# A change to a kernel

A Trainium2 kernel in raw Bass. Each change is traced through the code before it is run; then its result is given, and at the end why.

## The inputs

From the reference program:

~~~python
kernel_name = 'mk_xattn_ffn_d1_seqx_r8_c86f24'
~~~

The reference program's inputs, by name, type and shape:

~~~text
x: float32 [16, 128, 256]
ctx_1024: float32 [16, 128, 128]
fside_BxSx2_0: float32 [16, 128, 2]
L0_xattn_Wq: float32 [256, 256]
L0_xattn_Wkv: float32 [128, 512]
L0_xattn_Wout: float32 [256, 256]
L0_xattn_bout: float32 [256]
L0_ffn_gate_w: float32 [256, 8]
L0_ffn_gate_b: float32 [8]
L0_ffn_w1: float32 [8, 256, 1024]
L0_ffn_b1: float32 [8, 1024]
L0_ffn_w2: float32 [8, 1024, 256]
L0_ffn_b2: float32 [8, 256]
~~~

## The kernel

This version passes the check below. Parts that the changes do not touch are left out, as marked.

~~~python
from contextlib import ExitStack
import math
import numpy as np
import concourse.bass as bass
from concourse import mybir
F32 = mybir.dt.float32
F16 = mybir.dt.float16
I32 = mybir.dt.int32
ALU = mybir.AluOpType
ACT = mybir.ActivationFunctionType
AX = mybir.AxisListType
P = 128
B = 16
D = 256
DC = D // P
CD = 128
H = 32
HD = D // H
SLOT = 32
ROWT = P // SLOT
HG = H // ROWT
UNITS = 8
UH = H // UNITS
VW = SLOT
HALF = UNITS // 2
FIRST = 4
NPB = 2
E = 8
F = 1024
FC = F // P
EPS = 1e-5
QS = 64.0
XS = 64.0
WS = 256.0
MROW = 3 * HD
EXP_SCALE = 1.0 / (QS * QS * math.sqrt(HD))
TWO_PI = 2.0 * math.pi
TILES = 2 * B + E - 1
RSQRT_OPS = 15
CHAIN2 = 11
RSQRT_MAGIC = float(0x5F3759DF)
def count(b, per, k=None):
    return b * per + (per if k is None else k)
def rsqrt(eng, var, y, t, ti, done, base):
    n = [0]
    def chain(ins):
        n[0] += 1
        ins.then_inc(done, 1)
        eng.wait_ge(done, base + n[0])
    chain(eng.tensor_scalar(t[:, 0], var, EPS, None, ALU.add))
    chain(eng.tensor_copy(t[:, 1], t[:, 0].bitcast(I32)))
# ... lines 52 to 59 left out
def build(nc, x, ctx_in, pos, wq, wkv, wout, bout, gate_w, gate_b, w1, b1, w2, b2, out):
    with ExitStack() as ctx:
        def sb(name, shape, dt):
            return ctx.enter_context(nc.sbuf_tensor(name, shape, dt))
        x1 = sb("x1", [P, B * D], F32)
        logits = sb("logits", [P, B, E], F32)
        w1h = sb("w1h", [P, E * DC * F], F16)
        w1l = sb("w1l", [P, E * DC * F], F16)
        w2h = sb("w2h", [P, E * FC * D], F16)
        w2l = sb("w2l", [P, E * FC * D], F16)
        ident = sb("ident", [P, P], F32)
        ident16 = sb("ident16", [P, P], F16)
        x2_dram = nc.dram_tensor("x2_dram", (B * P, 2 * D), F16, kind="Internal").ap()
        y_dram = nc.dram_tensor("y_dram", (2 * B * P + TILES * P, D), F32, kind="Internal").ap()
        attention(nc, x, ctx_in, pos, wq, wkv, wout, bout, gate_w, gate_b, w1, w2,
                  x1, logits, w1h, w1l, w2h, w2l, ident, ident16, x2_dram)
        experts(nc, b1, b2, out, x1, logits, w1h, w1l, w2h, w2l, ident, ident16, x2_dram, y_dram)
def attention(nc, x, ctx_in, pos, wq, wkv, wout, bout, gate_w, gate_b, w1, w2,
              x1, logits, w1h, w1l, w2h, w2l, ident, ident16, x2_dram):
    w1_chunks = w1.rearrange("e (k p) f -> (e k) p f", p=P)
    w2_chunks = w2.rearrange("e (h c p) d -> (e h) p c d", p=P, h=2)
    with ExitStack() as ctx:
        def sb(name, shape, dt):
            return ctx.enter_context(nc.sbuf_tensor(name, shape, dt))
        def bank(name, shape, dt):
            return ctx.enter_context(nc.psum_tensor(name, shape, dt))
        def sem(name):
            return ctx.enter_context(nc.semaphore(name))
# ... lines 88 to 125 left out
        x2 = sb("x2", [P, 2, 2 * D], F16)
# ... lines 127 to 137 left out
        tk_16 = s_bank[0][:, :].bitcast(F16)
        tq2_16 = s_bank[1][:, :].bitcast(F16)
        names = """consts_ready setup_v setup_a setup_p x_loaded x_rest_loaded pos_loaded small_loaded
        w1_loaded w2_loaded tables_ready slots_ready stats1_ready
        pe_xT pe_qk pe_v pe_tk pe_tq1 pe_tq2 pe_s pe_st pe_av pe_oT pe_attnT pe_out pe_x2T pe_gate
        act_xT act_qk act_v act_tk act_x1 act_hi act_exp act_o act_attnT act_x2hi act_x2T act_w
        dve_ws dve_max dve_m dve_tq1 dve_tq2 dve_rec dve_norm dve_x1 dve_bn dve_stats dve_gate
        dve_xhat pool_xb pool_mul pool_rope pool_lo dve_chain dve_x2 pool_x2lo pool_w""".split()
        sems = {n: sem(n) for n in names}
        (consts_ready, setup_v, setup_a, setup_p, x_loaded, x_rest_loaded, pos_loaded, small_loaded,
         w1_loaded, w2_loaded, tables_ready, slots_ready, stats1_ready,
         pe_xT, pe_qk, pe_v, pe_tk, pe_tq1, pe_tq2, pe_s, pe_st, pe_av, pe_oT, pe_attnT, pe_out, pe_x2T, pe_gate,
         act_xT, act_qk, act_v, act_tk, act_x1, act_hi, act_exp, act_o, act_attnT, act_x2hi, act_x2T, act_w,
         dve_ws, dve_max, dve_m, dve_tq1, dve_tq2, dve_rec, dve_norm, dve_x1, dve_bn, dve_stats, dve_gate,
         dve_xhat, pool_xb, pool_mul, pool_rope, pool_lo, dve_chain, dve_x2, pool_x2lo, pool_w) = [sems[n] for n in names]
        ctx_loaded = [sem(f"ctx_loaded{i}") for i in range(2)]
        x2_stored = [sem(f"x2_stored{i}") for i in range(2)]
        def paired(b, par):
            return 8 * b + (16 if par == 0 else 8)
        def run_steps(eng, step):
            for s in range(-2, 4):
                step(s, s % 2)
            with eng.Fori(2, B // 2 - 2) as pair:
                step(2 * pair, 0)
                step(2 * pair + 1, 1)
            for s in range(B - 4, B + 3):
                step(s, s % 2)
        def has(b):
            return not isinstance(b, int) or 0 <= b < B
        def peeled(s):
            return isinstance(s, int)
        block = ctx.enter_context(nc.Block())
        @block.sync
        def _(sp):
            sp.dma_start(pos_sb[:], pos.rearrange("b p c -> p b c")).then_inc(pos_loaded, 16)
            x1_by_batch = x1[:, :].rearrange("p (b d) -> p b d", b=B)
            x_by_batch = x.rearrange("b p d -> p b d")
            sp.dma_start(x1_by_batch[:, 0:FIRST], x_by_batch[:, 0:FIRST]).then_inc(x_loaded, 16)
            for i in range(2):
                sp.dma_start(ctx_sb[:, i, :], ctx_in[i]).then_inc(ctx_loaded[i], 16)
            sp.dma_start(wq_sb[:], wq.rearrange("(c p) n -> p c n", p=P)).then_inc(small_loaded, 16)
            sp.dma_start(wkv_sb[:], wkv).then_inc(small_loaded, 16)
            sp.dma_start(x1_by_batch[:, FIRST:B], x_by_batch[:, FIRST:B]).then_inc(x_rest_loaded, 16)
            wout_heads = wout.rearrange("(a i j d) n -> a j i d n", a=2, i=UH, d=HD)
            for u in range(UNITS):
                sp.dma_start(wout_sb[(u % HALF) * SLOT:(u % HALF + 1) * SLOT, u // HALF, :],
                             wout_heads[u % 2, u // 2]).then_inc(small_loaded, 16)
            sp.dma_start(gw_sb[:], gate_w.rearrange("(c p) n -> p c n", p=P)).then_inc(small_loaded, 16)
            sp.dma_start(bout_bc[:], bout.rearrange("(a d) -> a d", a=1).to_broadcast([P, D])).then_inc(small_loaded, 16)
            sp.dma_start(gb_bc[:], gate_b.rearrange("(a d) -> a d", a=1).to_broadcast([P, E])).then_inc(small_loaded, 16)
            def step(s, par):
                c = s + 4
                if has(c):
                    sp.wait_ge(pe_xT, count(s + 2, 1))
                    sp.dma_start(ctx_sb[:, par, :], ctx_in[c] if peeled(s) else ctx_in[bass.ds(c, 1)].rearrange("a p c -> (a p) c")).then_inc(ctx_loaded[par], 16)
                if has(s + 1):
                    if has(s):
                        sp.wait_ge(act_w, count(s, 2))
                        sp.wait_ge(pool_w, count(s, 2))
                    c = s + 1
                    one = w1_chunks[c] if peeled(s) else w1_chunks[bass.ds(c, 1)].rearrange("a p f -> (a p) f")
                    two = w2_chunks[c] if peeled(s) else w2_chunks[bass.ds(c, 1)].rearrange("a p c d -> (a p) c d")
                    sp.dma_start(w1_stage[:], one).then_inc(w1_loaded, 16)
                    sp.dma_start(w2_stage[:].rearrange("p (c d) -> p c d", d=D), two).then_inc(w2_loaded, 16)
                b = s - 2
                if has(b):
                    sp.wait_ge(pool_x2lo, count(b, 1))
                    sp.dma_start(x2_dram[bass.ds(b * P, P), :], x2[:, par, :]).then_inc(x2_stored[par], 16)
            run_steps(sp, step)
            for i in range(2):
                sp.wait_ge(x2_stored[i], 16 * (B // 2))
        @block.gpsimd
        def _(pool):
            pool.memset(ident[:], 0.0).then_inc(setup_p, 1)
            pool.wait_ge(setup_p, 1)
            pool.affine_select(out=ident[:], in_=ident[:], compare_op=ALU.not_equal, fill=1.0, base=0,
                               pattern=[[-1, P]], channel_multiplier=1).then_inc(setup_p, 1)
            pool.wait_ge(setup_p, 2)
            pool.tensor_copy(ident16[:], ident[:]).then_inc(consts_ready, 1)
            pool.memset(qx[0][:], 0.0)
            pool.memset(qx[1][:], 0.0)
# ... lines 219 to 221 left out
            pool.wait_ge(setup_p, 3)
            pool.memset(kx[:, :, MROW], QS).then_inc(slots_ready, 1)
            def alone():
                pool.wait_ge(consts_ready, 1)
            def add_bias(b):
                pool.wait_ge(dve_xhat, count(b, 1))
                alone()
                xb = x1[:, bass.ds(b * D, D)]
                pool.tensor_tensor(xb, xb, bout_bc[:], ALU.add).then_inc(pool_xb, 1)
            def step(s, par):
                b = s + 1
                if has(b):
                    pool.wait_ge(act_hi, count(b, 1))
                    q4 = qx[1 - par][:].rearrange("p h (k d) -> p h k d", d=HD)
                    k4 = kx[:].rearrange("p h (k d) -> p h k d", d=HD)
                    pool.tensor_tensor(q4[:, :, 2, :], qk[:, 0, :].rearrange("p (h d) -> p h d", d=HD), q4[:, :, 0, :],
                                       ALU.subtract)
                    pool.tensor_tensor(k4[:, :, 1, :], qk[:, 1, :].rearrange("p (h d) -> p h d", d=HD), k4[:, :, 0, :],
                                       ALU.subtract).then_inc(pool_lo, 1)
                if has(s):
                    pool.wait_ge(act_w, count(s, 2, 1))
                    alone()
                    pool.tensor_tensor(w1l[:, bass.ds(s * F, F)], w1_stage[:], w1h[:, bass.ds(s * F, F)],
                                       ALU.subtract).then_inc(pool_w, 1)
                    pool.wait_ge(act_w, count(s, 2))
                    alone()
                    pool.tensor_tensor(w2l[:, bass.ds(s * F, F)], w2_stage[:], w2h[:, bass.ds(s * F, F)],
                                       ALU.subtract).then_inc(pool_w, 1)
                b = s + 2
                if has(b):
                    pool.wait_ge(act_qk, count(b, 1))
                    if peeled(b) and b == 0:
                        pool.wait_ge(tables_ready, 1)
                    for i, (dst, table) in enumerate(((qks, sin8), (qk, cos8))):
                        for j in range(2):
                            tab = table[:, bass.ds(b * HD, HD)].rearrange("p (a d) -> p a d", a=1).to_broadcast([P, H, HD])
                            pool.tensor_tensor(dst[:, j, :].rearrange("p (h d) -> p h d", d=HD),
                                               qk[:, j, :].rearrange("p (h d) -> p h d", d=HD), tab, ALU.mult).then_inc(pool_mul, 1)
                    pool.wait_ge(pool_mul, count(b, 4))
                    pairs_c = qk[:].rearrange("p i (n e) -> p (i n) e", e=2)
                    pairs_s = qks[:].rearrange("p i (n e) -> p (i n) e", e=2)
                    pool.tensor_tensor(pairs_c[:, :, 0], pairs_c[:, :, 0], pairs_s[:, :, 1], ALU.add)
                    pool.tensor_tensor(pairs_c[:, :, 1], pairs_c[:, :, 1], pairs_s[:, :, 0], ALU.add).then_inc(pool_rope, 1)
                b = s - 2
                if has(b):
                    pool.wait_ge(act_x2hi, count(b, 1))
                    pool.tensor_tensor(x2[:, par, D:2 * D], x2f[:], x2[:, par, 0:D],
                                       ALU.subtract).then_inc(pool_x2lo, 1)
                if has(s + 2):
                    add_bias(s + 2)
# ... lines 272 to 282 left out
            def split_weights(s, k):
                stage, hi, ready = ((w1_stage, w1h, 1), (w2_stage, w2h, 2))[k]
                act.wait_ge(dve_ws, count(s, 2, ready))
                act.copy(hi[:, bass.ds(s * F, F)], stage[:]).then_inc(act_w, 1)
# ... lines 287 to 369 left out
            def chain(ins):
                n[0] += 1
                ins.then_inc(setup_v, 1)
                dve.wait_ge(setup_v, n[0])
# ... lines 374 to 406 left out
            def normalize(b):
                dve.tensor_scalar(xhat[:], x1[:, bass.ds(b * D, D)], mv1[:, bass.ds(b * 2, 1)], rs1[:, bass.ds(b, 1)],
                                  ALU.subtract, ALU.mult).then_inc(dve_xhat, 1)
# ... lines 410 to 503 left out
            def pack_T(dst, src, done):
                for g in range(HG):
                    last = pe.transpose(dst[:, g * P:(g + 1) * P],
                                        src[:, g * ROWT:(g + 1) * ROWT, :].rearrange("p h d -> p (h d)"), ident16[:])
                last.then_inc(done, 1)
# ... lines 509 to 630 left out
                    pe.wait_ge(dve_m, count(s, 1))
                    pack_T(tq2_16, qx[par], pe_tq2)
            run_steps(pe, step)
def experts(nc, b1, b2, out, x1, logits, w1h, w1l, w2h, w2l, ident, ident16, x2_dram, y_dram):
    with ExitStack() as ctx:
        def sb(name, shape, dt):
            return ctx.enter_context(nc.sbuf_tensor(name, shape, dt))
        def bank(name, shape, dt):
            return ctx.enter_context(nc.psum_tensor(name, shape, dt))
        def sem(name):
            return ctx.enter_context(nc.semaphore(name))
        LAP = 6
        KT = 16
# ... lines 644 to 648 left out
        iota_f = sb("iota_f", [P, P], F32)
        mark_i = sb("mark_i", [P, B], I32)
        marks = sb("marks", [P, 2, B], F32)
        pad_i = sb("pad_i", [P, TILES], I32)
        tile_first_i = sb("tile_first_i", [P, TILES], I32)
        tile_first = sb("tile_first", [P, TILES], F32)
        pad_rows = sb("pad_rows", [P, TILES], F32)
        b1_rows = sb("b1_rows", [E * FC, P], F32)
        b1T = sb("b1T", [P, E * FC], F32)
        b2_bc = sb("b2_bc", [P, E * D], F32)
# ... lines 659 to 666 left out
        top1 = sb("top1", [P, B], F32)
        top2 = sb("top2", [P, B], F32)
        norm = sb("norm", [P, B], F32)
        weight = [sb(f"weight{i}", [P, B], F32) for i in range(2)]
        slot_f = sb("slot_f", [P, 2, B], F32)
        slot_i = sb("slot_i", [P, 2, B], I32)
        place_i = sb("place_i", [P, 2, B], I32)
# ... lines 674 to 676 left out
        place_hot = sb("place_hot", [P, 2, B, P], F16)
# ... lines 678 to 688 left out
        slot_mark = sb("slot_mark", [P, TILES], F32)
        slot_token = sb("slot_token", [P, TILES], F32)
        slot_row = sb("slot_row", [P, TILES], F32)
        slot_pad = sb("slot_pad", [P, TILES], F32)
        token_ids = sb("token_ids", [P, TILES], I32)
        row_ids = sb("row_ids", [P, TILES], I32)
        spare = sb("spare", [P, 1], F32)
        tile_tokens = [sb(f"tile_tokens{i}", [P, 1], I32) for i in range(2)]
        tile_rows = [sb(f"tile_rows{i}", [P, 1], I32) for i in range(2)]
        xg = [sb(f"xg{i}", [P, 2 * D], F16) for i in range(2)]
        xgT = [sb(f"xgT{i}", [P, 2 * DC, P], F16) for i in range(2)]
        h = [sb(f"h{i}", [P, FC * P], F32) for i in range(2)]
        hh = [sb(f"hh{i}", [P, FC * P], F16) for i in range(2)]
        hl = [sb(f"hl{i}", [P, FC * P], F16) for i in range(2)]
        y = [sb(f"y{i}", [P, D], F32) for i in range(2)]
        QB = B // 4
        yq = [place_hot[:].rearrange("p k b q -> p (k b q)").bitcast(F32).rearrange("p (k b d) -> p k b d", k=2, b=QB),
              sb("yq1", [P, 2, QB, D], F32)]
        h_bank = [bank(f"h_bank{i}", [P, 512], F32) for i in range(4)]
        x_bank = bank("x_bank", [P, 1024], F16)
        y_bank = [bank(f"y_bank{i}", [P, 512], F32) for i in range(2)]
        r_bank = bank("r_bank", [P, 512], F32)
        names = """consts ranks_in loaded shifted exp_ready routed ranks_ready tile_eq_ready b1_ready
        tile_hot_ready place_hot_ready marks_in ids_ready pe_b1 table_ready pool_hot pool_tokens pool_rows
        pe_x pe_h pe_y dve_x dve_hi dve_lo dve_y act_h combined stored""".split()
        sems = {n: sem("e_" + n) for n in names}
        (consts, ranks_in, loaded, shifted, exp_ready, routed, ranks_ready, tile_eq_ready, b1_ready,
         tile_hot_ready, place_hot_ready, marks_in, ids_ready, pe_b1, table_ready, pool_hot, pool_tokens, pool_rows,
         pe_x, pe_h, pe_y, dve_x, dve_hi, dve_lo, dve_y, act_h, combined, stored) = [sems[n] for n in names]
        x_gathered = [sem(f"x_gathered{i}") for i in range(2)]
        y_scattered = [sem(f"y_scattered{i}") for i in range(2)]
        y_loaded = [sem(f"y_loaded{i}") for i in range(2)]
        CONSTS = 13
        def shared(i, par):
            return 8 * i + (16 if par == 0 else 8)
        def within(i):
            return not isinstance(i, int) or 0 <= i < TILES
        def run_tiles(eng, step, engine=None, table=None, most=0):
            def numbers(i, n):
                if table is None:
                    return [None] * n
                _, values = nc.values_load_multi_w_load_instructions(
                    table[0:1, bass.ds(i, n)], engines=[engine], min_val=0, max_val=most,
                    skip_runtime_bounds_check_because="the tables hold a count of experts, from 0 and cut at E-1, times a size")
                return list(values)
            at = [None] * 3 + numbers(0, LAP + 1)
            for i in range(-3, LAP):
                step(i, i % 2, at[i + 3:i + 5])
            with eng.Fori(1, (TILES - 3) // LAP) as lap:
                at = numbers(LAP * lap, LAP + 1)
                for i in range(LAP):
                    step(LAP * lap + i, i % 2, at[i:i + 2])
            at = numbers(TILES - 3, 4)
            for i in range(3):
                step(TILES - 3 + i, (TILES - 3 + i) % 2, at[i:i + 2])
        def bc(ap, shape, at):
            s = {1: "p (a n) -> p a n", 2: "p (n a) -> p n a"}[at]
            return ap.rearrange(s, a=1).to_broadcast(shape)
        block = ctx.enter_context(nc.Block())
        @block.sync
        def _(sp):
            sp.dma_start(b1_rows[:], b1.rearrange("e (c p) -> (e c) p", p=P)).then_inc(loaded, 16)
            sp.dma_start(b2_bc[:], b2.rearrange("(a e) d -> a (e d)", a=1).to_broadcast([P, E * D])).then_inc(loaded, 16)
            for i in range(2):
                sp.wait_ge(y_scattered[i], 16 * ((TILES + 1 - i) // 2))
            rows = y_dram[0:2 * B * P, :].rearrange("(k b p) d -> k p b d", k=2, p=P)
            for q in range(B // QB):
                if q >= 2:
                    sp.wait_ge(combined, (q - 1) * QB)
                for k in range(2):
                    sp.dma_start(yq[q % 2][:, k], rows[k, :, q * QB:(q + 1) * QB]).then_inc(y_loaded[q % 2], 16)
        @block.gpsimd
        def _(pool):
            pool.memset(ones[:], 1.0).then_inc(consts, 1)
            pool.iota(iota_i[:], pattern=[[1, P]], base=0, channel_multiplier=0).then_inc(consts, 1)
            pool.iota(mark_i[:], pattern=[[P, B]], base=1, channel_multiplier=1).then_inc(consts, 1)
            pool.iota(pad_i[:], pattern=[[P, TILES]], base=2 * B * P, channel_multiplier=1).then_inc(consts, 1)
            pool.iota(tile_first_i[:], pattern=[[P, TILES]], base=0, channel_multiplier=0).then_inc(consts, 1)
            pool.memset(lower[:], 1.0).then_inc(consts, 1)
            pool.wait_ge(consts, 6)
            pool.affine_select(out=below[:], in_=ones[:], compare_op=ALU.is_gt, fill=0.0, base=0,
                               pattern=[[1, P]], channel_multiplier=-1).then_inc(consts, 1)
            pool.affine_select(out=lower[:], in_=lower[:], compare_op=ALU.is_gt, fill=0.0, base=0,
                               pattern=[[1, E], [-1, E]], channel_multiplier=0).then_inc(consts, 1)
            pool.tensor_copy(iota_f[:], iota_i[:]).then_inc(consts, 1)
            pool.tensor_copy(iota_16[:], iota_i[:]).then_inc(consts, 1)
            pool.tensor_copy(pad_rows[:], pad_i[:]).then_inc(consts, 1)
            pool.tensor_copy(tile_first[:], tile_first_i[:]).then_inc(consts, 1)
            pool.tensor_copy(marks[:, 0, :], mark_i[:]).then_inc(consts, 1)
            pool.wait_ge(consts, CONSTS)
            pool.tensor_scalar(marks[:, 1, :], marks[:, 0, :], -1.0, None, ALU.mult).then_inc(pool_hot, 1)
            pool.wait_ge(pool_hot, 1)
            for k in range(2):
                pool.wait_ge(tile_eq_ready, k + 1)
                pool.tensor_tensor(tile_hot[:, k], tile_hot[:, k], bc(marks[:, k, :], [P, B, TILES], 2), ALU.mult).then_inc(tile_hot_ready, 1)
            def column(dst, ids, i, done):
                pool.wait_ge(consts, CONSTS)
                pool.tensor_copy(dst[:], ids[:, bass.ds(i, 1)]).then_inc(done, 1)
                pool.wait_ge(done, i + 1)
                if not isinstance(i, int):
                    pool.tensor_tensor(spare[:], ones[:, 0:1], ones[:, 0:1], ALU.mult)
            pool.wait_ge(ids_ready, 1)
            def step(i, par, _):
                if within(i + 3):
                    t = i + 3
                    tp = 1 - par
                    if not isinstance(i, int) or t >= 2:
                        pool.wait_ge(pe_x, t - 1)
                    column(tile_tokens[tp], token_ids, t, pool_tokens)
                    pool.indirect_dma_start(out=xg[tp][:], out_offset=None, in_=x2_dram,
                                            in_offset=bass.IndirectOffsetOnAxis(ap=tile_tokens[tp][:], axis=0)).then_inc(x_gathered[tp], 16)
                if within(i):
                    if not isinstance(i, int) or i >= 2:
                        pool.wait_ge(y_scattered[par], shared(i - 2, par))
                    pool.wait_ge(dve_y, i + 1)
                    column(tile_rows[par], row_ids, i, pool_rows)
                    pool.indirect_dma_start(out=y_dram, out_offset=bass.IndirectOffsetOnAxis(ap=tile_rows[par][:], axis=0),
                                            in_=y[par][:], in_offset=None).then_inc(y_scattered[par], 16)
            run_tiles(pool, step)
        @block.scalar
        def _(act):
            act.wait_ge(shifted, 1)
            act.activation(prob[:], prob[:], ACT.Exp).then_inc(exp_ready, 1)
            act.wait_ge(table_ready, 3)
            act.wait_ge(b1_ready, 1)
            def step(i, par, at):
                if not within(i + 1):
                    return
                t = i + 1
                for k in range(2):
                    act.wait_ge(pe_h, count(t, 2, k + 1))
                    if not isinstance(t, int) or t >= 2:
                        act.wait_ge(dve_lo, count(t - 2, 2, k + 1))
                    for c in range(4):
                        f = 4 * k + c
                        last = act.activation(h[1 - par][:, f * P:(f + 1) * P], h_bank[2 * (1 - par) + k][:, c * P:(c + 1) * P],
                                              ACT.Gelu_apprx_tanh, bias=b1T[:, bass.ds(at[1] + f, 1)], scale=1.0 / (XS * WS))
                    last.then_inc(act_h, 1)
            run_tiles(act, step, mybir.EngineType.Activation, b1_at, (E - 1) * FC)
            for b in range(B):
                act.wait_ge(combined, b + 1)
                act.dma_start(out[b], x1[:, b * D:(b + 1) * D]).then_inc(stored, 16)
            act.wait_ge(stored, 16 * B)
        @block.vector
        def _(dve):
            n = [0]
            def chain(ins):
                n[0] += 1
                ins.then_inc(routed, 1)
                dve.wait_ge(routed, n[0])
            full = [P, B, E]
            chain(dve.tensor_reduce(top[:], logits[:], AX.X, ALU.max))
            dve.tensor_tensor(prob[:], logits[:], bc(top[:], full, 2), ALU.subtract).then_inc(shifted, 1)
            dve.wait_ge(exp_ready, 1)
            chain(dve.tensor_reduce(norm[:], prob[:], AX.X, ALU.add))
            chain(dve.reciprocal(norm[:], norm[:]))
            chain(dve.tensor_tensor(prob[:], prob[:], bc(norm[:], full, 2), ALU.mult))
            dve.wait_ge(consts, CONSTS)
            experts_iota = iota_f[:, 0:E].rearrange("p (a e) -> p a e", a=1).to_broadcast(full)
            def best(p, value, mask):
# ... lines 849 to 856 left out
            dve.tensor_tensor(chosen[:], first[:], second[:], ALU.add).then_inc(ranks_in, 1)
            chain(dve.tensor_tensor(norm[:], top1[:], top2[:], ALU.add))
            chain(dve.reciprocal(norm[:], norm[:]))
            dve.tensor_tensor(weight[0][:], top1[:], norm[:], ALU.mult)
            chain(dve.tensor_tensor(weight[1][:], top2[:], norm[:], ALU.mult))
            dve.wait_ge(ranks_ready, 1)
            ranks = r_bank[:, 0:P].rearrange("p (b e) -> p b e", e=E)
            thresholds = iota_f[:, 0:KT].rearrange("p (a k) -> p a k", a=1).to_broadcast([P, E, KT])
# ... lines 865 to 882 left out
            for k in range(2):
                dve.tensor_tensor(tile_hot[:, k], columns, bc(tile_start[:, k, :], by_tile, 2), ALU.is_equal).then_inc(tile_eq_ready, 1)
            for k in range(2):
                for b in range(B):
                    dve.tensor_scalar(place_hot[:, k, b, :], iota_16[:], place[:, k, b:b + 1], None,
                                      ALU.is_equal).then_inc(place_hot_ready, 1)
            dve.wait_ge(pe_b1, 1)
            dve.tensor_copy(b1T[:], h_bank[0][:, 0:E * FC]).then_inc(b1_ready, 1)
            dve.wait_ge(marks_in, 1)
            chain(dve.tensor_copy(slot_mark[:], y_bank[1][:, 0:TILES]))
            dve.tensor_scalar(slot_row[:], slot_mark[:], 0.0, float(B * P), ALU.is_lt, ALU.mult)
            dve.scalar_tensor_tensor(slot_pad[:], slot_mark[:], 0.0, pad_rows[:], ALU.is_equal, ALU.mult)
            chain(dve.scalar_tensor_tensor(slot_token[:], slot_mark[:], -1.0, slot_mark[:], ALU.mult, ALU.max))
            chain(dve.tensor_scalar(slot_token[:], slot_token[:], 1.0, -1.0, ALU.max, ALU.add))
            dve.tensor_copy(token_ids[:], slot_token[:])
            chain(dve.tensor_tensor(slot_row[:], slot_row[:], slot_token[:], ALU.add))
            chain(dve.tensor_tensor(slot_row[:], slot_row[:], slot_pad[:], ALU.add))
            dve.tensor_copy(row_ids[:], slot_row[:]).then_inc(ids_ready, 1)
            chain(dve.tensor_tensor(ends[:], starts[:], tiles[:], ALU.add))
            chain(dve.tensor_tensor(past[:], ends[0:1, :].rearrange("p (a e) -> p a e", a=1).to_broadcast([1, TILES + 1, E]),
                                    iota_f[0:1, 0:TILES + 1].rearrange("p (t a) -> p t a", a=1).to_broadcast([1, TILES + 1, E]), ALU.is_le))
            chain(dve.tensor_reduce(tile_f[:], past[:], AX.X, ALU.add))
            for at, size in ((w_at, DC * F), (b1_at, FC), (b2_at, D)):
                dve.tensor_scalar(at[:], tile_f[:], float(E - 1), float(size), ALU.min, ALU.mult).then_inc(table_ready, 1)
            dve.wait_ge(loaded, 32)
            dve.wait_ge(table_ready, 3)
            def step(i, par, at):
                def split(t, tp, k):
                    half = slice(k * 512, (k + 1) * 512)
                    dve.wait_ge(act_h, count(t, 2, k + 1))
                    if k == 0 and (not isinstance(t, int) or t >= 2):
                        dve.wait_ge(pe_y, t - 1)
                    dve.tensor_scalar(hh[tp][:, half], h[tp][:, half], XS, None, ALU.mult).then_inc(dve_hi, 1)
                    dve.wait_ge(dve_hi, count(t, 2, k + 1))
                    dve.scalar_tensor_tensor(hl[tp][:, half], h[tp][:, half], XS, hh[tp][:, half],
                                             ALU.mult, ALU.subtract).then_inc(dve_lo, 1)
                if within(i):
                    split(i, par, 1)
                if within(i + 2):
                    t = i + 2
                    dve.wait_ge(pe_x, t + 1)
                    if not isinstance(t, int) or t >= 2:
                        dve.wait_ge(pe_h, count(t - 2, 2))
                    dve.tensor_copy(xgT[par][:], x_bank[:, 0:2 * D].rearrange("p (c t) -> p c t", t=P)).then_inc(dve_x, 1)
                if within(i + 1):
                    split(i + 1, 1 - par, 0)
                if within(i):
                    dve.wait_ge(pe_y, i + 1)
                    if not isinstance(i, int) or i >= 2:
                        dve.wait_ge(y_scattered[par], shared(i - 2, par))
                    dve.scalar_tensor_tensor(y[par][:], y_bank[par][:, 0:D], 1.0 / (XS * WS), b2_bc[:, bass.ds(at[0], D)],
                                             ALU.mult, ALU.add).then_inc(dve_y, 1)
            run_tiles(dve, step, mybir.EngineType.DVE, b2_at, (E - 1) * D)
            for b in range(B):
                q, j = divmod(b, QB)
                xb = x1[:, b * D:(b + 1) * D]
                if j == 0:
                    dve.wait_ge(y_loaded[q % 2], 32 * (q // 2 + 1))
                chain(dve.scalar_tensor_tensor(xb, yq[q % 2][:, 0, j], weight[0][:, b:b + 1], xb, ALU.mult, ALU.add))
                dve.scalar_tensor_tensor(xb, yq[q % 2][:, 1, j], weight[1][:, b:b + 1], xb, ALU.mult, ALU.add).then_inc(combined, 1)
        @block.tensor
        def _(pe):
            pe.wait_ge(loaded, 32)
            pe.transpose(h_bank[0][:, 0:E * FC], b1_rows[:], ident[0:E * FC, 0:E * FC]).then_inc(pe_b1, 1)
            pe.wait_ge(consts, CONSTS)
            pe.wait_ge(ranks_in, 1)
            flat = chosen[:].rearrange("p b e -> p (b e)")
            pe.matmul(r_bank[:, 0:P], below[:], flat, start=True, stop=False)
            for b in range(B - 1):
                after = bc(chosen[:, b, :], [P, B - 1 - b, E], 1)
                pe.matmul(r_bank[:, (b + 1) * E:P].rearrange("p (b e) -> p b e", e=E), ones[:], after, start=False, stop=(b == B - 2))
            for b in range(B):
                last = pe.matmul(r_bank[:, P:P + E], ones[:], chosen[:, b, :], start=(b == 0), stop=(b == B - 1))
            last.then_inc(ranks_ready, 1)
            for k in range(2):
                pe.wait_ge(tile_hot_ready, k + 1)
                for b in range(B):
                    pe.wait_ge(place_hot_ready, k * B + b + 1)
                    last = pe.matmul(y_bank[1][:, 0:TILES], place_hot[:, k, b, :], tile_hot[:, k, b, :],
                                     start=(k == 0 and b == 0), stop=(k == 1 and b == B - 1))
            last.then_inc(marks_in, 1)
            pe.wait_ge(ids_ready, 1)
            pe.wait_ge(b1_ready, 1)
            pe.wait_ge(table_ready, 3)
            def step(i, par, at):
                t, tp = i + 1, 1 - par
                if within(t):
                    pe.wait_ge(dve_x, t + 1)
                for f in range(FC):
                    k, c = divmod(f, 4)
                    if within(t):
                        if c == 0 and (not isinstance(t, int) or t >= 2):
                            pe.wait_ge(act_h, count(t - 2, 2, k + 1))
                        terms = [(w, x, d) for d in range(DC) for w, x in ((w1h, 0), (w1h, DC), (w1l, 0))]
                        for m, (w, x, d) in enumerate(terms):
                            last = pe.matmul(h_bank[2 * tp + k][:, c * P:(c + 1) * P],
                                             w[:, bass.ds(at[1] + (d * F + f * P), P)], xgT[tp][:, x + d, :],
                                             start=(m == 0), stop=(m == len(terms) - 1))
                        if c == 3:
                            last.then_inc(pe_h, 1)
                    if f == 3 and within(i + 2):
                        pe.wait_ge(x_gathered[par], shared(i + 2, par))
                        if not isinstance(i, int) or i + 2 >= 1:
                            pe.wait_ge(dve_x, i + 2)
                        for n in range(2 * DC):
                            last = pe.transpose(x_bank[:, n * P:(n + 1) * P], xg[par][:, n * P:(n + 1) * P], ident16[:])
                        last.then_inc(pe_x, 1)
                    if within(i):
                        if f == 0 and (not isinstance(i, int) or i >= 2):
                            pe.wait_ge(dve_y, i - 1)
                        if c == 0:
                            pe.wait_ge(dve_lo, count(i, 2, k + 1))
                        for m, (a, w) in enumerate(((hh, w2h), (hl, w2h), (hh, w2l))):
                            last = pe.matmul(y_bank[par][:, 0:D], a[par][:, f * P:(f + 1) * P],
                                             w[:, bass.ds(at[0] + f * D, D)],
                                             start=(f == 0 and m == 0), stop=(f == FC - 1 and m == 2))
                if within(i):
                    last.then_inc(pe_y, 1)
            run_tiles(pe, step, mybir.EngineType.PE, w_at, (E - 1) * DC * F)
_INS = ['x', 'ctx_1024', 'fside_BxSx2_0', 'L0_xattn_Wq', 'L0_xattn_Wkv', 'L0_xattn_Wout', 'L0_xattn_bout',
        'L0_ffn_gate_w', 'L0_ffn_gate_b', 'L0_ffn_w1', 'L0_ffn_b1', 'L0_ffn_w2', 'L0_ffn_b2']
_OUTS = [((16, 128, 256), 'float32')]
def kernel(**inputs):
# ... lines 1006 to 1011 left out
    for name in _INS:
        a = _np.ascontiguousarray(inputs[name])
        arrays[f"in_{name}_dram"] = a
        args.append(nc.dram_tensor(f"in_{name}_dram", a.shape, _mybir.dt.from_np(a.dtype), kind="ExternalInput").ap())
    for i, (shape, dtype) in enumerate(_OUTS):
        dt = _mybir.dt.from_np(_np.dtype(dtype))
        args.append(nc.dram_tensor(f"out_{i}_dram", shape, dt, kind="ExternalOutput").ap())
# ... lines 1019 to 1023 left out
~~~

## The check

Each version is built for the chip and then run in the instruction-level simulator with its race detector on. The run must end, and the outputs must be finite and agree with the reference within bounds. A version can fail by a data race, a semaphore race, a deadlock, NaN or inf, wrong values, a read of memory that it has not written, or a refusal by the build. The simulator fills memory that was never written with NaN and refuses most reads of bytes that still belong to an earlier tile.

## Change 1, to the kernel above

~~~diff
--- before.py
+++ after.py
@@ -35,6 +35,7 @@
 MROW = 3 * HD
 EXP_SCALE = 1.0 / (QS * QS * math.sqrt(HD))
 TWO_PI = 2.0 * math.pi
+ROW = 2 * D + 4
 TILES = 2 * B + E - 1
 RSQRT_OPS = 15
 CHAIN2 = 11
@@ -69,13 +70,13 @@
         w2l = sb("w2l", [P, E * FC * D], F16)
         ident = sb("ident", [P, P], F32)
         ident16 = sb("ident16", [P, P], F16)
-        x2_dram = nc.dram_tensor("x2_dram", (B * P, 2 * D), F16, kind="Internal").ap()
-        y_dram = nc.dram_tensor("y_dram", (2 * B * P + TILES * P, D), F32, kind="Internal").ap()
+        x2_dram = nc.dram_tensor("x2_dram", (B * P, ROW), F16, kind="Internal").ap()
+        sum_dram = nc.dram_tensor("sum_dram", (B * P + P, D), F32, kind="Internal").ap()
         attention(nc, x, ctx_in, pos, wq, wkv, wout, bout, gate_w, gate_b, w1, w2,
-                  x1, logits, w1h, w1l, w2h, w2l, ident, ident16, x2_dram)
-        experts(nc, b1, b2, out, x1, logits, w1h, w1l, w2h, w2l, ident, ident16, x2_dram, y_dram)
+                  x1, logits, w1h, w1l, w2h, w2l, ident, ident16, x2_dram, sum_dram)
+        experts(nc, b1, b2, out, x1, logits, w1h, w1l, w2h, w2l, ident, ident16, x2_dram, sum_dram)
 def attention(nc, x, ctx_in, pos, wq, wkv, wout, bout, gate_w, gate_b, w1, w2,
-              x1, logits, w1h, w1l, w2h, w2l, ident, ident16, x2_dram):
+              x1, logits, w1h, w1l, w2h, w2l, ident, ident16, x2_dram, sum_dram):
     w1_chunks = w1.rearrange("e (k p) f -> (e k) p f", p=P)
     w2_chunks = w2.rearrange("e (h c p) d -> (e h) p c d", p=P, h=2)
     with ExitStack() as ctx:
@@ -138,14 +139,14 @@
         tk_16 = s_bank[0][:, :].bitcast(F16)
         tq2_16 = s_bank[1][:, :].bitcast(F16)
         names = """consts_ready setup_v setup_a setup_p x_loaded x_rest_loaded pos_loaded small_loaded
-        w1_loaded w2_loaded tables_ready slots_ready stats1_ready
+        w1_loaded w2_loaded tables_ready slots_ready stats1_ready sum_stored
         pe_xT pe_qk pe_v pe_tk pe_tq1 pe_tq2 pe_s pe_st pe_av pe_oT pe_attnT pe_out pe_x2T pe_gate
         act_xT act_qk act_v act_tk act_x1 act_hi act_exp act_o act_attnT act_x2hi act_x2T act_w
         dve_ws dve_max dve_m dve_tq1 dve_tq2 dve_rec dve_norm dve_x1 dve_bn dve_stats dve_gate
         dve_xhat pool_xb pool_mul pool_rope pool_lo dve_chain dve_x2 pool_x2lo pool_w""".split()
         sems = {n: sem(n) for n in names}
         (consts_ready, setup_v, setup_a, setup_p, x_loaded, x_rest_loaded, pos_loaded, small_loaded,
-         w1_loaded, w2_loaded, tables_ready, slots_ready, stats1_ready,
+         w1_loaded, w2_loaded, tables_ready, slots_ready, stats1_ready, sum_stored,
          pe_xT, pe_qk, pe_v, pe_tk, pe_tq1, pe_tq2, pe_s, pe_st, pe_av, pe_oT, pe_attnT, pe_out, pe_x2T, pe_gate,
          act_xT, act_qk, act_v, act_tk, act_x1, act_hi, act_exp, act_o, act_attnT, act_x2hi, act_x2T, act_w,
          dve_ws, dve_max, dve_m, dve_tq1, dve_tq2, dve_rec, dve_norm, dve_x1, dve_bn, dve_stats, dve_gate,
@@ -202,10 +203,14 @@
                 b = s - 2
                 if has(b):
                     sp.wait_ge(pool_x2lo, count(b, 1))
-                    sp.dma_start(x2_dram[bass.ds(b * P, P), :], x2[:, par, :]).then_inc(x2_stored[par], 16)
+                    sp.dma_start(x2_dram[bass.ds(b * P, P), 0:2 * D], x2[:, par, :]).then_inc(x2_stored[par], 16)
+                    sp.wait_ge(act_x1, count(b, 1))
+                    sp.dma_start(sum_dram[bass.ds(b * P, P), :], x1[:, bass.ds(b * D, D)]).then_inc(sum_stored, 16)
             run_steps(sp, step)
+            sp.dma_start(sum_dram[B * P:(B + 1) * P, :], x1[:, 0:D]).then_inc(sum_stored, 16)
             for i in range(2):
                 sp.wait_ge(x2_stored[i], 16 * (B // 2))
+            sp.wait_ge(sum_stored, 16 * (B + 1))
         @block.gpsimd
         def _(pool):
             pool.memset(ident[:], 0.0).then_inc(setup_p, 1)
@@ -631,7 +636,7 @@
                     pe.wait_ge(dve_m, count(s, 1))
                     pack_T(tq2_16, qx[par], pe_tq2)
             run_steps(pe, step)
-def experts(nc, b1, b2, out, x1, logits, w1h, w1l, w2h, w2l, ident, ident16, x2_dram, y_dram):
+def experts(nc, b1, b2, out, x1, logits, w1h, w1l, w2h, w2l, ident, ident16, x2_dram, sum_dram):
     with ExitStack() as ctx:
         def sb(name, shape, dt):
             return ctx.enter_context(nc.sbuf_tensor(name, shape, dt))
@@ -649,10 +654,10 @@
         iota_f = sb("iota_f", [P, P], F32)
         mark_i = sb("mark_i", [P, B], I32)
         marks = sb("marks", [P, 2, B], F32)
-        pad_i = sb("pad_i", [P, TILES], I32)
+        pad_i = sb("pad_i", [P, 1], I32)
         tile_first_i = sb("tile_first_i", [P, TILES], I32)
         tile_first = sb("tile_first", [P, TILES], F32)
-        pad_rows = sb("pad_rows", [P, TILES], F32)
+        pad_row = sb("pad_row", [P, 1], F32)
         b1_rows = sb("b1_rows", [E * FC, P], F32)
         b1T = sb("b1T", [P, E * FC], F32)
         b2_bc = sb("b2_bc", [P, E * D], F32)
@@ -667,7 +672,7 @@
         top1 = sb("top1", [P, B], F32)
         top2 = sb("top2", [P, B], F32)
         norm = sb("norm", [P, B], F32)
-        weight = [sb(f"weight{i}", [P, B], F32) for i in range(2)]
+        weights = sb("weights", [P, B, 2], F32)
         slot_f = sb("slot_f", [P, 2, B], F32)
         slot_i = sb("slot_i", [P, 2, B], I32)
         place_i = sb("place_i", [P, 2, B], I32)
@@ -690,34 +695,32 @@
         slot_token = sb("slot_token", [P, TILES], F32)
         slot_row = sb("slot_row", [P, TILES], F32)
         slot_pad = sb("slot_pad", [P, TILES], F32)
+        is_choice = [sb(f"is_choice{i}", [P, TILES], F32) for i in range(2)]
+        slot_weight = sb("slot_weight", [P, TILES], F32)
         token_ids = sb("token_ids", [P, TILES], I32)
         row_ids = sb("row_ids", [P, TILES], I32)
         spare = sb("spare", [P, 1], F32)
         tile_tokens = [sb(f"tile_tokens{i}", [P, 1], I32) for i in range(2)]
         tile_rows = [sb(f"tile_rows{i}", [P, 1], I32) for i in range(2)]
-        xg = [sb(f"xg{i}", [P, 2 * D], F16) for i in range(2)]
+        xg = [sb(f"xg{i}", [P, ROW], F16) for i in range(2)]
         xgT = [sb(f"xgT{i}", [P, 2 * DC, P], F16) for i in range(2)]
         h = [sb(f"h{i}", [P, FC * P], F32) for i in range(2)]
         hh = [sb(f"hh{i}", [P, FC * P], F16) for i in range(2)]
         hl = [sb(f"hl{i}", [P, FC * P], F16) for i in range(2)]
         y = [sb(f"y{i}", [P, D], F32) for i in range(2)]
-        QB = B // 4
-        yq = [place_hot[:].rearrange("p k b q -> p (k b q)").bitcast(F32).rearrange("p (k b d) -> p k b d", k=2, b=QB),
-              sb("yq1", [P, 2, QB, D], F32)]
         h_bank = [bank(f"h_bank{i}", [P, 512], F32) for i in range(4)]
         x_bank = bank("x_bank", [P, 1024], F16)
         y_bank = [bank(f"y_bank{i}", [P, 512], F32) for i in range(2)]
         r_bank = bank("r_bank", [P, 512], F32)
         names = """consts ranks_in loaded shifted exp_ready routed ranks_ready tile_eq_ready b1_ready
         tile_hot_ready place_hot_ready marks_in ids_ready pe_b1 table_ready pool_hot pool_tokens pool_rows
-        pe_x pe_h pe_y dve_x dve_hi dve_lo dve_y act_h combined stored""".split()
+        pe_x pe_h pe_y dve_x dve_weight dve_hi dve_lo dve_yb dve_y act_h weights_ready weights_stored stored""".split()
         sems = {n: sem("e_" + n) for n in names}
         (consts, ranks_in, loaded, shifted, exp_ready, routed, ranks_ready, tile_eq_ready, b1_ready,
          tile_hot_ready, place_hot_ready, marks_in, ids_ready, pe_b1, table_ready, pool_hot, pool_tokens, pool_rows,
-         pe_x, pe_h, pe_y, dve_x, dve_hi, dve_lo, dve_y, act_h, combined, stored) = [sems[n] for n in names]
+         pe_x, pe_h, pe_y, dve_x, dve_weight, dve_hi, dve_lo, dve_yb, dve_y, act_h, weights_ready, weights_stored, stored) = [sems[n] for n in names]
         x_gathered = [sem(f"x_gathered{i}") for i in range(2)]
         y_scattered = [sem(f"y_scattered{i}") for i in range(2)]
-        y_loaded = [sem(f"y_loaded{i}") for i in range(2)]
         CONSTS = 13
         def shared(i, par):
             return 8 * i + (16 if par == 0 else 8)
@@ -744,25 +747,28 @@
         def bc(ap, shape, at):
             s = {1: "p (a n) -> p a n", 2: "p (n a) -> p n a"}[at]
             return ap.rearrange(s, a=1).to_broadcast(shape)
+        PARTS = 4
+        out_rows = out.rearrange("b p d -> (b p) d")
         block = ctx.enter_context(nc.Block())
         @block.sync
         def _(sp):
             sp.dma_start(b1_rows[:], b1.rearrange("e (c p) -> (e c) p", p=P)).then_inc(loaded, 16)
             sp.dma_start(b2_bc[:], b2.rearrange("(a e) d -> a (e d)", a=1).to_broadcast([P, E * D])).then_inc(loaded, 16)
+            sp.wait_ge(weights_ready, 1)
+            sp.dma_start(x2_dram[:, 2 * D:ROW].rearrange("(b p) c -> p b c", p=P),
+                         weights[:].rearrange("p b k -> p (b k)").bitcast(F16).rearrange("p (b c) -> p b c", b=B)).then_inc(weights_stored, 16)
             for i in range(2):
                 sp.wait_ge(y_scattered[i], 16 * ((TILES + 1 - i) // 2))
-            rows = y_dram[0:2 * B * P, :].rearrange("(k b p) d -> k p b d", k=2, p=P)
-            for q in range(B // QB):
-                if q >= 2:
-                    sp.wait_ge(combined, (q - 1) * QB)
-                for k in range(2):
-                    sp.dma_start(yq[q % 2][:, k], rows[k, :, q * QB:(q + 1) * QB]).then_inc(y_loaded[q % 2], 16)
+            rows = B * P // PARTS
+            for i in range(PARTS):
+                sp.dma_start(out_rows[i * rows:(i + 1) * rows, :], sum_dram[i * rows:(i + 1) * rows, :]).then_inc(stored, 16)
+            sp.wait_ge(stored, 16 * PARTS)
         @block.gpsimd
         def _(pool):
             pool.memset(ones[:], 1.0).then_inc(consts, 1)
             pool.iota(iota_i[:], pattern=[[1, P]], base=0, channel_multiplier=0).then_inc(consts, 1)
             pool.iota(mark_i[:], pattern=[[P, B]], base=1, channel_multiplier=1).then_inc(consts, 1)
-            pool.iota(pad_i[:], pattern=[[P, TILES]], base=2 * B * P, channel_multiplier=1).then_inc(consts, 1)
+            pool.iota(pad_i[:], pattern=[[0, 1]], base=B * P, channel_multiplier=1).then_inc(consts, 1)
             pool.iota(tile_first_i[:], pattern=[[P, TILES]], base=0, channel_multiplier=0).then_inc(consts, 1)
             pool.memset(lower[:], 1.0).then_inc(consts, 1)
             pool.wait_ge(consts, 6)
@@ -772,7 +778,7 @@
                                pattern=[[1, E], [-1, E]], channel_multiplier=0).then_inc(consts, 1)
             pool.tensor_copy(iota_f[:], iota_i[:]).then_inc(consts, 1)
             pool.tensor_copy(iota_16[:], iota_i[:]).then_inc(consts, 1)
-            pool.tensor_copy(pad_rows[:], pad_i[:]).then_inc(consts, 1)
+            pool.tensor_copy(pad_row[:], pad_i[:]).then_inc(consts, 1)
             pool.tensor_copy(tile_first[:], tile_first_i[:]).then_inc(consts, 1)
             pool.tensor_copy(marks[:, 0, :], mark_i[:]).then_inc(consts, 1)
             pool.wait_ge(consts, CONSTS)
@@ -788,22 +794,25 @@
                 if not isinstance(i, int):
                     pool.tensor_tensor(spare[:], ones[:, 0:1], ones[:, 0:1], ALU.mult)
             pool.wait_ge(ids_ready, 1)
+            pool.wait_ge(weights_stored, 16)
             def step(i, par, _):
                 if within(i + 3):
                     t = i + 3
                     tp = 1 - par
                     if not isinstance(i, int) or t >= 2:
-                        pool.wait_ge(pe_x, t - 1)
+                        pool.wait_ge(dve_weight, count(t - 2, 2))
                     column(tile_tokens[tp], token_ids, t, pool_tokens)
                     pool.indirect_dma_start(out=xg[tp][:], out_offset=None, in_=x2_dram,
                                             in_offset=bass.IndirectOffsetOnAxis(ap=tile_tokens[tp][:], axis=0)).then_inc(x_gathered[tp], 16)
                 if within(i):
                     if not isinstance(i, int) or i >= 2:
                         pool.wait_ge(y_scattered[par], shared(i - 2, par))
+                    if not isinstance(i, int) or i >= 1:
+                        pool.wait_ge(y_scattered[1 - par], shared(i - 1, 1 - par))
                     pool.wait_ge(dve_y, i + 1)
                     column(tile_rows[par], row_ids, i, pool_rows)
-                    pool.indirect_dma_start(out=y_dram, out_offset=bass.IndirectOffsetOnAxis(ap=tile_rows[par][:], axis=0),
-                                            in_=y[par][:], in_offset=None).then_inc(y_scattered[par], 16)
+                    pool.indirect_dma_start(out=sum_dram, out_offset=bass.IndirectOffsetOnAxis(ap=tile_rows[par][:], axis=0),
+                                            in_=y[par][:], in_offset=None, compute_op=ALU.add).then_inc(y_scattered[par], 16)
             run_tiles(pool, step)
         @block.scalar
         def _(act):
@@ -825,10 +834,6 @@
                                               ACT.Gelu_apprx_tanh, bias=b1T[:, bass.ds(at[1] + f, 1)], scale=1.0 / (XS * WS))
                     last.then_inc(act_h, 1)
             run_tiles(act, step, mybir.EngineType.Activation, b1_at, (E - 1) * FC)
-            for b in range(B):
-                act.wait_ge(combined, b + 1)
-                act.dma_start(out[b], x1[:, b * D:(b + 1) * D]).then_inc(stored, 16)
-            act.wait_ge(stored, 16 * B)
         @block.vector
         def _(dve):
             n = [0]
@@ -857,8 +862,8 @@
             dve.tensor_tensor(chosen[:], first[:], second[:], ALU.add).then_inc(ranks_in, 1)
             chain(dve.tensor_tensor(norm[:], top1[:], top2[:], ALU.add))
             chain(dve.reciprocal(norm[:], norm[:]))
-            dve.tensor_tensor(weight[0][:], top1[:], norm[:], ALU.mult)
-            chain(dve.tensor_tensor(weight[1][:], top2[:], norm[:], ALU.mult))
+            dve.tensor_tensor(weights[:, :, 0], top1[:], norm[:], ALU.mult)
+            dve.tensor_tensor(weights[:, :, 1], top2[:], norm[:], ALU.mult).then_inc(weights_ready, 1)
             dve.wait_ge(ranks_ready, 1)
             ranks = r_bank[:, 0:P].rearrange("p (b e) -> p b e", e=E)
             thresholds = iota_f[:, 0:KT].rearrange("p (a k) -> p a k", a=1).to_broadcast([P, E, KT])
@@ -890,14 +895,14 @@
             dve.tensor_copy(b1T[:], h_bank[0][:, 0:E * FC]).then_inc(b1_ready, 1)
             dve.wait_ge(marks_in, 1)
             chain(dve.tensor_copy(slot_mark[:], y_bank[1][:, 0:TILES]))
-            dve.tensor_scalar(slot_row[:], slot_mark[:], 0.0, float(B * P), ALU.is_lt, ALU.mult)
-            dve.scalar_tensor_tensor(slot_pad[:], slot_mark[:], 0.0, pad_rows[:], ALU.is_equal, ALU.mult)
+            dve.scalar_tensor_tensor(slot_pad[:], slot_mark[:], 0.0, pad_row[:].to_broadcast([P, TILES]), ALU.is_equal, ALU.mult)
             chain(dve.scalar_tensor_tensor(slot_token[:], slot_mark[:], -1.0, slot_mark[:], ALU.mult, ALU.max))
             chain(dve.tensor_scalar(slot_token[:], slot_token[:], 1.0, -1.0, ALU.max, ALU.add))
-            dve.tensor_copy(token_ids[:], slot_token[:])
-            chain(dve.tensor_tensor(slot_row[:], slot_row[:], slot_token[:], ALU.add))
-            chain(dve.tensor_tensor(slot_row[:], slot_row[:], slot_pad[:], ALU.add))
-            dve.tensor_copy(row_ids[:], slot_row[:]).then_inc(ids_ready, 1)
+            dve.tensor_copy(token_ids[:], slot_token[:]).then_inc(ids_ready, 1)
+            chain(dve.tensor_tensor(slot_row[:], slot_token[:], slot_pad[:], ALU.add))
+            dve.tensor_copy(row_ids[:], slot_row[:])
+            dve.tensor_scalar(is_choice[0][:], slot_mark[:], 0.0, None, ALU.is_gt)
+            chain(dve.tensor_scalar(is_choice[1][:], slot_mark[:], 0.0, None, ALU.is_lt))
             chain(dve.tensor_tensor(ends[:], starts[:], tiles[:], ALU.add))
             chain(dve.tensor_tensor(past[:], ends[0:1, :].rearrange("p (a e) -> p a e", a=1).to_broadcast([1, TILES + 1, E]),
                                     iota_f[0:1, 0:TILES + 1].rearrange("p (t a) -> p t a", a=1).to_broadcast([1, TILES + 1, E]), ALU.is_le))
@@ -924,6 +929,11 @@
                     if not isinstance(t, int) or t >= 2:
                         dve.wait_ge(pe_h, count(t - 2, 2))
                     dve.tensor_copy(xgT[par][:], x_bank[:, 0:2 * D].rearrange("p (c t) -> p c t", t=P)).then_inc(dve_x, 1)
+                    pair = xg[par][:, 2 * D:ROW].bitcast(F32)
+                    this = slot_weight[:, bass.ds(t, 1)]
+                    dve.tensor_scalar(this, pair[:, 0:1], is_choice[0][:, bass.ds(t, 1)], None, ALU.mult).then_inc(dve_weight, 1)
+                    dve.wait_ge(dve_weight, count(t, 2, 1))
+                    dve.scalar_tensor_tensor(this, pair[:, 1:2], is_choice[1][:, bass.ds(t, 1)], this, ALU.mult, ALU.add).then_inc(dve_weight, 1)
                 if within(i + 1):
                     split(i + 1, 1 - par, 0)
                 if within(i):
@@ -931,15 +941,10 @@
                     if not isinstance(i, int) or i >= 2:
                         dve.wait_ge(y_scattered[par], shared(i - 2, par))
                     dve.scalar_tensor_tensor(y[par][:], y_bank[par][:, 0:D], 1.0 / (XS * WS), b2_bc[:, bass.ds(at[0], D)],
-                                             ALU.mult, ALU.add).then_inc(dve_y, 1)
+                                             ALU.mult, ALU.add).then_inc(dve_yb, 1)
+                    dve.wait_ge(dve_yb, i + 1)
+                    dve.tensor_scalar(y[par][:], y[par][:], slot_weight[:, bass.ds(i, 1)], None, ALU.mult).then_inc(dve_y, 1)
             run_tiles(dve, step, mybir.EngineType.DVE, b2_at, (E - 1) * D)
-            for b in range(B):
-                q, j = divmod(b, QB)
-                xb = x1[:, b * D:(b + 1) * D]
-                if j == 0:
-                    dve.wait_ge(y_loaded[q % 2], 32 * (q // 2 + 1))
-                chain(dve.scalar_tensor_tensor(xb, yq[q % 2][:, 0, j], weight[0][:, b:b + 1], xb, ALU.mult, ALU.add))
-                dve.scalar_tensor_tensor(xb, yq[q % 2][:, 1, j], weight[1][:, b:b + 1], xb, ALU.mult, ALU.add).then_inc(combined, 1)
         @block.tensor
         def _(pe):
             pe.wait_ge(loaded, 32)
~~~

### Trace

1. The hunks, in the diff's order.
   - `ROW = 2 * D + 4` = 516 fp16 elements, 1032 bytes.
   - `x2_dram` rows widen to ROW. `y_dram` is replaced by `sum_dram`, (2048 + 128) x 256 F32.
   - Attention: semaphore `sum_stored`; SP stores `x2` to columns 0:512 and `x1` of batch b to `sum_dram`, one extra store to rows 2048:2176, and a final wait.
   - Experts: `pad_i`/`pad_row` become [P,1]; `weight` pair becomes `weights` [P,16,2]; new `is_choice`, `slot_weight`; `xg` widens; `yq` goes.
   - Semaphores: `combined`, `y_loaded` go; `dve_weight`, `dve_yb`, `weights_ready`, `weights_stored` come.
   - SP: stores the weights into `x2_dram[:, 512:516]`; at the end copies `sum_dram` to `out`.
   - Pool: a wait for `weights_stored`; the gather waits on `dve_weight` instead of `pe_x`; the scatter waits on the previous scatter and accumulates.
   - ACT: the output loop goes.
   - DVE: routing tail rewritten, `ids_ready` moved earlier, two weight instructions per tile, y scaled in place, final combine removed.

2. SP in attention. At s, b = s-2, after `sp.wait_ge(pool_x2lo, count(b, 1))` comes `sp.wait_ge(act_x1, count(b, 1))`, then the read of `x1[:, bass.ds(b * D, D)]`. Is x1 final there? The ACT code that writes x1 and increments `act_x1` is left out. The printed chain is `pool_x2lo` after `act_x2hi`, and x2f comes from the second normalization. A printed writer, `add_bias(s + 2)`, runs for batch b at step b-2, four steps earlier. The printed lines show no later writer. Whether `act_x1` rises once per batch cannot be read here; nothing visible contradicts it.

3. `sum_stored`: 16 batch stores plus the pad store make 17 x 16 = 272, equal to `16 * (B + 1)`. Several DMAs share it, but the only wait is for the total, which needs every increment. The pad store reads batch 0 of x1 after `run_steps`, far past its write. All 2176 rows are therefore written, and x1 fully read, before SP leaves the block.

4. The weights store. `weights` is [P,16,2] F32, viewed as [P,64] fp16 and then [P,16,4]; the destination `"(b p) c -> p b c"` is [128,16,4] with rows of 516. Shapes match, and each run of 4 is contiguous. DVE writes column 0, then column 1 with `weights_ready`. The first has no increment: can SP see it unfinished? The Trainium skill describes the VectorE queue as strict FIFO, the next instruction starting after the pipe drains, so the second's completion follows the first. The removed chain also held a wait; what follows is `dve.wait_ge(ranks_ready, 1)`, and no printed later line reads `weights` on DVE. Lines 865 to 882 are left out.

5. Gather contents. Pool passes `ids_ready`, then `weights_stored` 16, then gathers whole rows of 516. Columns 0:512 come from attention, 512:516 from this store. No byte of `xg` is unwritten, and SP's store needs nothing from Pool that comes after that wait, so there is no cycle.

6. Moved `ids_ready`. It now fires on the `token_ids` copy, before `row_ids` is written. Does Pool read `row_ids` too soon? Its first read is `column(tile_rows[par], row_ids, 0, ...)`, after `pool.wait_ge(dve_y, 1)`. `dve_y` comes from DVE instructions after the chained `is_choice[1]`, which follows the copy. PE's use of `ids_ready` protects `y_bank[1]`, whose read into `slot_mark` was chained earlier. Both readers are covered.

7. Routing values. A pad mark 0 gives token max(0,1)-1 = 0, row 0 + 2048 + p, both choices 0. Mark +5 gives token 4, choice 0; mark -5 gives token 4, choice 1. `slot_row` reads `slot_token` (chained) and `slot_pad` (before two chains). Pad rows 2048..2175 lie inside `sum_dram`. `CONSTS` is still 6 + 7 = 13.

8. Duplicate destinations. The skill's DMA page warns that repeated indices in one accumulating scatter keep only one addend, and that overlapping accumulates lose writes. Within a tile, one expert serves all slots and a token picks two different experts, so real rows are distinct; pad rows differ by p. Between tiles, Pool waits for `y_scattered[1 - par]` at `shared(i - 1, 1 - par)`: i=1: 16; i=2: shared(1,1)=16; i=7: shared(6,0)=64, the fourth even scatter; i=38: shared(37,1)=304, the nineteenth odd one. Each is the full count, so one scatter is in flight at a time. It is issued from GpSimd, which accumulation requires.

9. `xg` reuse. For t, Pool waits `dve_weight >= 2*(t-1)`: t=2: 2, t=3: 4, t=38: 74. Tile t-2's second weight instruction brings exactly that. DVE reached it after `dve.wait_ge(pe_x, t + 1)`, so PE's transposes of that tile are done as well; the dropped `pe_x` wait is implied. Parity: DVE's t = i+2 has parity par, PE reads `xg[par]` for i+2, Pool uses 1-par for i+3. All agree. DVE's own read follows the gather through PE's `x_gathered` wait.

10. Deadlock. Pool at i=-1 (t=2) needs `dve_weight` 2 from DVE at i=-2, which needs `pe_x` 1, which needs gather 0 from Pool at i=-3. In a middle trip, Pool at i needs weights of tile i+1, made by DVE at i-1 before `dve_y` of tile i-1, which Pool already awaited. At i=36 there is no further gather. No cycle.

11. DVE hazards. `this` is written, then `dve_weight >= 2t+1`, then read and rewritten. The second result is read at step t for y; between them `split(i + 1, 1 - par, 0)` waits on a later `dve_hi`, which finishes after it. `is_choice[0]` precedes a chained instruction. For y, `dve_yb` i+1 is awaited before the in-place multiply with the same pattern. `dve_y` then releases both Pool and PE's `y_bank`. The buffer's previous scatter is awaited before the first write.

12. Operands. `xg[:, 512:516].bitcast(F32)` starts at byte 1024 of a 1032-byte row, both multiples of 4. Pointer scalars are [P,1] SBUF columns, F32, starting in partition 0. `pad_row[:].to_broadcast([P, TILES])` is a stride-0 read. How many registers the extra dynamic offsets take cannot be formed from the printed code. SBUF shrinks by about 8 KiB (`yq1`).

13. Output. SP waits 20 x 16 and 19 x 16 for 39 scatters, then copies four pieces of 512 rows and waits `stored` 64. The removed ACT and DVE loops took `combined` and `y_loaded` with them; no line still waits on either. The result x1 + w1(y+b2) + w2(y+b2) is the former sum; pads add 0 to rows never copied out.

14. Weighing. No printed line gives a fault. The riskiest new access is the accumulate into `sum_dram`, closed by `pool.wait_ge(y_scattered[1 - par], shared(i - 1, 1 - par))`. Remaining doubt sits in the unseen `act_x1` increments and in builder limits. A pass is the likely outcome.

Verdict before the run: it passes the check (chance of passing: 82 in 100).

### Result

The version produced NaN or inf.

~~~text
NonfiniteError: weights has 148 nan elements, 1.806640625%
~~~

## Trying a fix

The message names `weights` and counts 148 NaN as 1.806640625%, so its total is 8192 elements. `weights` holds 128 x 16 x 2 = 4096 F32, and only the change's view `weights[:]...bitcast(F16)` in SP's store has 8192. Half of those are low halves of F32 mantissas. About one in 32 has all five fp16 exponent bits set, near 128 of 4096, although the routing weights are finite. The gather of `x2_dram` into F16 `xg` would move the same patterns. A repair must move the weights under their own type. F32 rows of D + 2 serve both parts: a pair of finite fp16 values cannot have eight set F32 exponent bits. So the `x2` store, the weights store, the gather and `pair` become F32, and only PE's transposes view the first D columns as F16.

~~~diff
--- before.py
+++ after.py
@@ -36,5 +36,5 @@
 EXP_SCALE = 1.0 / (QS * QS * math.sqrt(HD))
 TWO_PI = 2.0 * math.pi
-ROW = 2 * D + 4
+ROW = D + 2
 TILES = 2 * B + E - 1
 RSQRT_OPS = 15
@@ -71,5 +71,5 @@
         ident = sb("ident", [P, P], F32)
         ident16 = sb("ident16", [P, P], F16)
-        x2_dram = nc.dram_tensor("x2_dram", (B * P, ROW), F16, kind="Internal").ap()
+        x2_dram = nc.dram_tensor("x2_dram", (B * P, ROW), F32, kind="Internal").ap()
         sum_dram = nc.dram_tensor("sum_dram", (B * P + P, D), F32, kind="Internal").ap()
         attention(nc, x, ctx_in, pos, wq, wkv, wout, bout, gate_w, gate_b, w1, w2,
@@ -204,5 +204,5 @@
                 if has(b):
                     sp.wait_ge(pool_x2lo, count(b, 1))
-                    sp.dma_start(x2_dram[bass.ds(b * P, P), 0:2 * D], x2[:, par, :]).then_inc(x2_stored[par], 16)
+                    sp.dma_start(x2_dram[bass.ds(b * P, P), 0:D], x2[:, par, :].bitcast(F32)).then_inc(x2_stored[par], 16)
                     sp.wait_ge(act_x1, count(b, 1))
                     sp.dma_start(sum_dram[bass.ds(b * P, P), :], x1[:, bass.ds(b * D, D)]).then_inc(sum_stored, 16)
@@ -703,5 +703,5 @@
         tile_tokens = [sb(f"tile_tokens{i}", [P, 1], I32) for i in range(2)]
         tile_rows = [sb(f"tile_rows{i}", [P, 1], I32) for i in range(2)]
-        xg = [sb(f"xg{i}", [P, ROW], F16) for i in range(2)]
+        xg = [sb(f"xg{i}", [P, ROW], F32) for i in range(2)]
         xgT = [sb(f"xgT{i}", [P, 2 * DC, P], F16) for i in range(2)]
         h = [sb(f"h{i}", [P, FC * P], F32) for i in range(2)]
@@ -756,6 +756,5 @@
             sp.dma_start(b2_bc[:], b2.rearrange("(a e) d -> a (e d)", a=1).to_broadcast([P, E * D])).then_inc(loaded, 16)
             sp.wait_ge(weights_ready, 1)
-            sp.dma_start(x2_dram[:, 2 * D:ROW].rearrange("(b p) c -> p b c", p=P),
-                         weights[:].rearrange("p b k -> p (b k)").bitcast(F16).rearrange("p (b c) -> p b c", b=B)).then_inc(weights_stored, 16)
+            sp.dma_start(x2_dram[:, D:ROW].rearrange("(b p) c -> p b c", p=P), weights[:]).then_inc(weights_stored, 16)
             for i in range(2):
                 sp.wait_ge(y_scattered[i], 16 * ((TILES + 1 - i) // 2))
@@ -930,5 +929,5 @@
                         dve.wait_ge(pe_h, count(t - 2, 2))
                     dve.tensor_copy(xgT[par][:], x_bank[:, 0:2 * D].rearrange("p (c t) -> p c t", t=P)).then_inc(dve_x, 1)
-                    pair = xg[par][:, 2 * D:ROW].bitcast(F32)
+                    pair = xg[par][:, D:ROW]
                     this = slot_weight[:, bass.ds(t, 1)]
                     dve.tensor_scalar(this, pair[:, 0:1], is_choice[0][:, bass.ds(t, 1)], None, ALU.mult).then_inc(dve_weight, 1)
@@ -990,6 +989,7 @@
                         if not isinstance(i, int) or i + 2 >= 1:
                             pe.wait_ge(dve_x, i + 2)
+                        halves = xg[par][:, 0:D].bitcast(F16)
                         for n in range(2 * DC):
-                            last = pe.transpose(x_bank[:, n * P:(n + 1) * P], xg[par][:, n * P:(n + 1) * P], ident16[:])
+                            last = pe.transpose(x_bank[:, n * P:(n + 1) * P], halves[:, n * P:(n + 1) * P], ident16[:])
                         last.then_inc(pe_x, 1)
                     if within(i):
~~~

Every weight now travels as a finite F32, and the fp16 pairs stay finite under the F32 view. Row bytes remain 258 x 4 = 1032, with weights at byte 1024, so space, indices and semaphores are unchanged. PE still sees 512 fp16 columns. The new risk is a refused view of `x2` or `xg`; similar ones already stand in the code. The accumulating scatter and the left-out `act_x1` increments may still hide a second fault, but a pass is more likely. Chance of passing: 82 in 100.

The patched version passed the check.

The run confirms that typing the rows, the stores and `xg` as F32 clears the message; it tested the hunks only together, and the patched version was not run on a chip. It does not show that the weights must move under their own type, as the try put it, only that this is enough. The patch only quiets the check: the DMAs move the same bytes. It gives up no overlap and no part of the change, but the F32 view of `x2` can hide an fp16 NaN or inf there from a check on those DMAs.

## Why change 1 failed

The deciding rule is read from the message, since the check's text does not state it: an operand is tested in the dtype of its access. Before the change, `x2_dram` carried only fp16 data and DVE read the `weight` pair as F32. A chip would likely be unharmed (not run). The Trainium skill describes an ordinary DMA as a memcpy. DVE reads the pair back as F32, PE only the first 512 halves.

The trace in hindsight. Step 4 passed over the fault. It quoted the view "[P,64] fp16 and then [P,16,4]" and closed on "Shapes match", assuming that a bitcast is invisible to the check. Setting `.bitcast(F16)` on F32 weights against the check's "NaN or inf" would have raised the question. Step 5 asked whether the bytes were written, and step 12 whether the F32 read-back was aligned; neither asked what values the bytes have as fp16. Step 14 therefore put the doubt in `act_x1` and builder limits.

Step 4 also rested the order for `weights[:, :, 0]` on the VectorE drain. That drain is a start-to-start gap and no data-visibility fence, and an instruction that is not held starts earlier, so that drain alone did not close the point. The patched version keeps those lines, so they did not cause this result.

The counts in steps 3, 8, 9 and 13 hold.

To carry over. When a change carries F32 data through a buffer of a narrower float dtype by `bitcast`, check which dtype each DMA presents to a NaN check. The low halves of F32 values can be fp16 NaN patterns, while an F32 view moves the same bytes, and a pair of finite fp16 values never reads as an F32 NaN or inf.
